# A change to a kernel

A Trainium2 kernel in Tile. Each change is traced through the code before it is run; then its result is given, and at the end why.

## The kernel

This version passes the check below. Parts that the changes do not touch are left out, as marked.

~~~python
import itertools
import math
from contextlib import ExitStack
import concourse.bass as bass
import concourse.tile as tile
from concourse import mybir
from concourse._compat import with_exitstack
F32 = mybir.dt.float32
BF = mybir.dt.bfloat16
I32 = mybir.dt.int32
I16 = mybir.dt.int16
AF = mybir.ActivationFunctionType
OP = mybir.AluOpType
AX = mybir.AxisListType
PSUM = bass.MemoryType.PSUM
# ... lines 16 to 18 left out
P = 128
LN_EPS = 1e-5
BIG = float(2**100)
CH = 7
# ... lines 23 to 28 left out
def chunks(n, size):
    return [(i, min(size, n - i)) for i in range(0, n, size)]
def rows(ap):
    return bass.AP(tensor=ap.tensor, offset=ap.offset, ap=[[0, P], [1, ap.size()]])
# ... lines 33 to 36 left out
        self.tiles = n_tiles(edges, self.nt)
# ... lines 38 to 43 left out
def tile_kernel(ctx, tc, src_ins, out):
    nc = tc.nc
    x_in = src_ins["x"]
    N, D = x_in.shape
    KD = D // P
    NT = -(-N // P)
    NP = NT * P
# ... lines 51 to 53 left out
    dram = ctx.enter_context(tc.tile_pool(name="dram", bufs=1, space=DRAM))
# ... lines 55 to 59 left out
    before = const.tile([P, P], F32, name="before")
    nc.vector.tensor_scalar(before, ji, 0.0, None, op0=OP.is_gt)
# ... lines 62 to 70 left out
    def place(e, src, dst, w, keep):
        C, T, NB = e.cols, e.tiles, e.nt
        full = e.edges // P
        rest = e.edges - full * P
        R = keep.tile([P, C, e.width], F32, name=f"{e.name}_r")
        row = keep.tile([P, C], I32, name=f"{e.name}_row")
        with tc.tile_pool(name=f"{e.name}_p", bufs=1) as p, \
                tc.tile_pool(name=f"{e.name}_ps", bufs=1, space=PSUM) as pp:
# ... lines 79 to 87 left out
            si = load("si", src, I32, 0)
# ... lines 89 to 163 left out
    def load_edges(e, pool):
        T = e.tiles
        si = pool.tile([P, T], I32, name="e_src")
        dl = pool.tile([P, T], F32, name="e_dst")
# ... lines 168 to 170 left out
        with tc.tile_pool(name="e_load", bufs=1) as lp:
# ... lines 172 to 190 left out
        nc.scalar.activation(sd, var, AF.Sqrt, bias=eps)
# ... lines 192 to 247 left out
    def gat(e, H, CD, ACC, NI, tab_a, tab_h):
        DH = H * CD
        W = DH + H
        G = 4
        T = e.tiles
        AW = H if tab_h is not None else W
        AO = AW - H
        with tc.tile_pool(name="gat", bufs=1) as gp:
            si, dl, _, br = load_edges(e, gp)
# ... lines 257 to 262 left out
            with tc.tile_pool(name="gmax", bufs=3) as mp, \
                    tc.tile_pool(name="gmax_ps", bufs=1, space=PSUM) as pp:
                for t0, n in chunks(T, G):
# ... lines 266 to 275 left out
                    at = mp.tile([G * H, P], F32, name="at")
# ... lines 277 to 304 left out
            with tc.tile_pool(name="gsum", bufs=3) as mp, \
                    tc.tile_pool(name="gsum_ps", bufs=2, space=PSUM) as pp:
# ... lines 307 to 341 left out
    def add_biases(gates, n_exp, b2):
        with tc.tile_pool(name="fb", bufs=2) as fp, tc.tile_pool(name="fb_ps", bufs=2, space=PSUM) as pp:
# ... lines 344 to 353 left out
    def ffn(XT, gates, W1, b1, W2, ln):
        n_exp, _, HD = W1.shape
        FC = HD // P
        with tc.tile_pool(name="ff", bufs=2) as fp, tc.tile_pool(name="ff_ps", bufs=3, space=PSUM) as pp:
# ... lines 358 to 365 left out
            for e in range(n_exp):
# ... lines 367 to 370 left out
                for c0, n in chunks(NP, 512):
                    if ln is not None:
# ... lines 373 to 377 left out
                        xs = xe[:, :, :n]
                    else:
                        xs = XT[:, :, c0:c0 + n]
# ... lines 381 to 391 left out
                        py = pp.tile([P, D], F32, name="py")
# ... lines 393 to 397 left out
    def expert_params(p, par_d, pre):
# ... lines 399 to 401 left out
        with nc.allow_non_contiguous_dma(reason="biases along the partitions"):
            parts = []
# ... lines 404 to 412 left out
    def routed_ffn(keep, tab_x, sel, gates, par_d, pre, beside, combine=None, calls=4):
# ... lines 414 to 417 left out
        NT = sel.shape[1]
        NP = NT * P
# ... lines 420 to 429 left out
        with tc.tile_pool(name="rk", bufs=1) as p, tc.tile_pool(name="rkw", bufs=4) as wp, \
                tc.tile_pool(name="rk_ps", bufs=1, space=PSUM) as pp:
# ... lines 432 to 504 left out
        def run_tiles(fp, pp, first, end, beside):
            def start_tile(j):
# ... lines 507 to 515 left out
                bb = fp.tile([P, D], F32, name="bb")
# ... lines 517 to 522 left out
                return pa, w1, w2, bb, xg
# ... lines 524 to 535 left out
            for j in range(first, end):
                pa, w1, w2, bb, _ = ahead.pop(0)
                hs = []
                for f in range(FC):
# ... lines 540 to 544 left out
                    nc.scalar.activation(h, ph, AF.Gelu, bias=pa[:, f:f + 1])
# ... lines 546 to 551 left out
                for i in range(2):
                    py = pp.tile([P, D], F32, name="py")
# ... lines 554 to 556 left out
                    nc.vector.tensor_add(y[:, i, :], py, bb)
                    st = nc.gpsimd.indirect_dma_start(
                        out=tab_y, out_offset=bass.IndirectOffsetOnAxis(ap=so[:, 2 * j + i:2 * j + i + 1], axis=0),
                        in_=y[:, i, :], in_offset=None, bounds_check=2 * NP - 1, oob_is_err=False)
                    tc.declare_no_dep(st.ins, group="tab_y", reason="each place has a row of its own")
                    tc.add_to_no_dep_group("tab_y", st.ins)
                for _ in range(calls):
                    next(beside, None)
            for _ in beside:
# ... lines 566 to 571 stand in the diff
        used = nc.values_load(more[0:1, 0:1], min_val=0, max_val=1,
                              skip_runtime_bounds_check_because="a comparison: 0 or 1")
        with tc.If(used == 1):
# ... lines 575 to 583 stand in the diff
                    for k in range(2):
                        nc.vector.scalar_tensor_tensor(x[:, t - t0], y[:, t - t0, k * D:(k + 1) * D], g2[:, t, k:k + 1],
# ... lines 586 to 591 stand in the diff
    X = None
    def hold_x(pool):
        nonlocal X
        X = pool.tile([P, NT, D], F32, name="X")
    def x_rows(ap):
        for t0, n in chunks(FULL, CH):
            yield ap[t0 * P:(t0 + n) * P].rearrange("(t p) d -> p t d", p=P), X[:, t0:t0 + n, :]
# ... lines 599 to 611 left out
    class Head:
        def __init__(self, pool, t0=0):
# ... lines 614 to 619 left out
            nc.sync.dma_start(self.br, rows(I["L0_ffn_br"]))
# ... lines 621 to 631 left out
        def ffn(self, keep, beside, combine=None, t0=0, calls=4):
            routed_ffn(keep, self.tab_x, self.sel[:, t0:], self.gates[:, t0:], self.par_d, "L0_ffn", beside, combine,
                       calls)
    EARLY = 22
    class EarlyPart:
# ... lines 637 to 739 left out
        def filled(self, mp, zo, base):
            n = self.n
            _, at = nc.values_load_multi_w_load_instructions(
# ... lines 743 to 754 left out
        def beside(self, par, lists):
            for _ in par:
                yield True
            for part in lists:
                with tc.tile_pool(name="srt", bufs=1) as sp, tc.tile_pool(name="srt_ps", bufs=1, space=PSUM) as pp:
                    for _ in part(sp, pp):
                        yield True
            while not self.ready:
                yield True
            with tc.tile_pool(name="ffa", bufs=1) as fp, tc.tile_pool(name="ffa_ps", bufs=2, space=PSUM) as pp:
                yield from self.run(fp, pp)
        def run(self, fp, pp):
# ... lines 767 to 796 left out
            for j in range(self.tiles):
# ... lines 798 to 804 left out
                bb = fp.tile([P, D], F32, name="bb")
# ... lines 806 to 872 left out
    def ffn0():
        with tc.tile_pool(name="f0", bufs=1) as f0:
            head = Head(f0)
            with tc.tile_pool(name="f0w", bufs=2) as lp, \
                    tc.tile_pool(name="f0_ps", bufs=2, space=PSUM) as pp:
                for _ in head.params(lp):
                    pass
                for t0, n in chunks(NT, CH):
                    xt = lp.tile([P, CH, D], F32, name="xt")
# ... lines 882 to 898 left out
        def tile(shape, name):
            return lp.tile([P] + shape, F32, name=f"r_{name}")
# ... lines 901 to 928 left out
    def layer1():
# ... lines 930 to 932 left out
        with tc.tile_pool(name="f1", bufs=1) as f1:
            gates = f1.tile([P, NT, E1], F32, name="gates1")
            with tc.tile_pool(name="g1", bufs=1) as g1:
                ACC = g1.tile([P, NT, D1 + H1], F32, name="ACC1")
                NI = g1.tile([P, NT, 2 * H1], F32, name="NI1")
                with tc.tile_pool(name="l1", bufs=2) as lp, tc.tile_pool(name="l1_ps", bufs=2, space=PSUM) as pp:
# ... lines 939 to 963 left out
                with tc.tile_pool(name="r1", bufs=1) as lp:
# ... lines 965 to 975 left out
            with tc.tile_pool(name="f1x", bufs=1) as fx:
                XT = fx.tile([P, KD, NP], F32, name="XT1")
# ... lines 978 to 980 left out
    def general():
        with ExitStack() as held1:
            keep1 = held1.enter_context(tc.tile_pool(name="keep1", bufs=1))
            with tc.tile_pool(name="gat0", bufs=1) as g0:
# ... lines 985 to 988 left out
                with tc.tile_pool(name="keep0", bufs=1) as keep0:
                    R0, row0 = place(e0, I["src"], I["dst"], I["edge_weight"], keep0)
                    scatter(e0, R0, row0)
                    with tc.tile_pool(name="l0", bufs=2) as lp, \
                            tc.tile_pool(name="l0_ps", bufs=2, space=PSUM) as pp:
# ... lines 994 to 1020 left out
                with tc.tile_pool(name="l0e", bufs=2) as lp:
                    bias = lp.tile([P, D], F32, name="bias", bufs=1)
# ... lines 1023 to 1037 left out
        with tc.tile_pool(name="n1", bufs=1) as n1:
            NE = n1.tile([P, NT * D], F32, name="NE")
            nc.vector.memset(NE, 0.0)
            with tc.tile_pool(name="n1e", bufs=1) as ep, tc.tile_pool(name="n1w", bufs=3) as mp, \
                    tc.tile_pool(name="n1_ps", bufs=4, space=PSUM) as pp:
                si, dl, wt, br = load_edges(e0, ep)
# ... lines 1044 to 1061 left out
            with tc.tile_pool(name="n1o", bufs=2) as lp, tc.tile_pool(name="n1o_ps", bufs=2, space=PSUM) as pp:
                w12 = lp.tile([P, 2, KD, D], F32, name="w12", bufs=1)
                nc.sync.dma_start(w12[:, 0], I["L1_gnn_W1"].rearrange("(k p) f -> p k f", p=P))
                nc.sync.dma_start(w12[:, 1], I["L1_gnn_W2"].rearrange("(k p) f -> p k f", p=P))
                bb = lp.tile([P, 2, D], F32, name="bb", bufs=1)
                nc.sync.dma_start(bb[:, 0], rows(I["L1_gnn_b1"]))
                nc.sync.dma_start(bb[:, 1], rows(I["L1_gnn_b2"]))
                bias = lp.tile([P, D], F32, name="bias", bufs=1)
# ... lines 1070 to 1103 left out
    Q = 8
    class Stream:
        def __init__(self, name, edges, slack, nodes, group=None, runs=False):
# ... lines 1107 to 1117 left out
            self.keep = dram.tile([(self.C * P + 2) * P], BF, name=f"{name}_keep")
# ... lines 1119 to 1153 left out
    def check_stream(s, dst, flag, last_d, dl_d, psum=None, lend=None):
        C, E = s.C, s.edges
        shape = [P, C, P]
        with ExitStack() as held:
# ... lines 1158 to 1195 left out
            at = p.tile(shape, F32, name="at")
# ... lines 1197 to 1228 left out
    def turn_rows(dst, src, C):
        with tc.tile_pool(name="turn_ps", bufs=2, space=PSUM) as pp:
# ... lines 1231 to 1249 left out
        t = pp.tile([P, 2 * P], F32, name="ips")
# ... lines 1251 to 1253 left out
    def one_hots(s, q, mp, ips, dl, oh, dtype=F32):
        t0, n = q * Q, min(Q, s.T - q * Q)
        bl = s.windows(t0, n)
        r = []
        for b, a, m in bl:
            o = mp.tile([P, Q, P], dtype, name="oh", bufs=oh)
            k = (s.wins[b][0] - s.wins[bl[0][0]][0]) // P
            nc.vector.tensor_tensor(o[:, :m], ips[:, None, k * P:(k + 1) * P].to_broadcast([P, m, P]),
                                    dl[:, a:a + m, None].to_broadcast([P, m, P]), op=OP.is_equal)
            r.append((b, a, m, o))
        return r
    def from_first_window(s, dl, p):
        base = p.tile([P, s.C * P], F32, name="base")
        if s.group is None:
            b0, start = s.windows(0, Q)[0][0], 0
            for q in range(-(-s.T // Q) + 1):
                b = s.windows(q * Q, min(Q, s.T - q * Q))[0][0] if q * Q < s.T else None
                if b != b0:
                    nc.gpsimd.memset(base[:, start:s.C * P if b is None else q * Q], float(P * b0))
                    b0, start = b, q * Q
        else:
            nc.gpsimd.memset(base[:, s.T:], 0.0)
            for i, n, first, step in s.runs:
                full = min(n, s.T // s.group - i)
                if full > 0:
                    nc.gpsimd.iota(base[:, i * s.group:(i + full) * s.group], pattern=[[step, full], [0, s.group]],
                                   base=first, channel_multiplier=0, allow_small_or_imprecise_dtypes=True)
                if full < n:
                    nc.gpsimd.memset(base[:, (i + full) * s.group:s.T], float(s.wins[-1][0]))
        nc.vector.tensor_sub(dl, dl, base)
# ... lines 1284 to 1291 left out
        return moves["wide"][:, P - off:2 * P - off]
    def gat_stream(s, H, CD, si, il, dl, tab, NI, early, done, parts=1, beside=None, pe=None):
        DH = H * CD
        W = DH + 2 * H
        T = s.T
        ND = 2 * H
# ... lines 1298 to 1304 stand in the diff
            nid = window_nodes(s, gp)
            nb_d = dram.tile([NP, 3 * ND], BF, name=f"{s.name}_nb") if s.group else None
            nbw, sums_of, ready, moved = {}, {}, [], []
            with tc.tile_pool(name="split", bufs=1) as sp:
                NB = (sp if s.group else gp).tile([P, NT, 3, ND], BF, name="NB")
                r = sp.tile([P, NT, ND], F32, name="r")
# ... lines 1311 to 1315 left out
                if s.group:
# ... lines 1317 to 1319 left out
            if s.group:
                row = pp.tile([P, 4, P], F32, name="zt")
                ips = row[:, 3]
                nc.scalar.copy(ips, iota)
            else:
                ips = place_iota(pp)
            pds = pp.tile([P, 2, Q, 3, ND], F32, name="pd")
            piece, Z, acc, turned, hots, dbs, kfs, ps, ended = {}, {}, {}, {}, {}, {}, {}, {}, []
            items, split = {}, {}
            beside = beside or (lambda *_: False)
# ... lines 1330 to 1339 left out
            def load(q):
                if q % LB == 0:
                    n = min(LB * Q, T - q * Q) * P
                    d = mp.tile([P, LB * Q * P], I16, name="db", bufs=2)
                    nc.sync.dma_start(d[:, :n], s.d16[q * Q * P:q * Q * P + n][None, :].to_broadcast([P, n]))
                    for k in range(LB):
                        dbs[q + k] = d[:, k * Q * P:(k + 1) * Q * P]
                if q % PB == 0:
                    i = q // PB
                    kf = kfs[i] = mp.tile([P, 3 * P + 1], BF, name="kf", bufs=3)
                    nc.sync.dma_start(kf, bass.AP(tensor=s.keep.tensor, offset=s.keep.offset + i * B * P,
                                                  ap=[[P, B], [0, H], [1, 3 * P + 1]]))
            def load_nodes():
                w = gp.tile([P, len(s.wins), 3 * ND], BF, name="nbw")
                for i, n, f, step in s.runs:
                    for a, m in ((0, min(8, n)), (8, n - 8)):
                        if m > 0:
                            nc.sync.dma_start(w[:, i + a:i + a + m], bass.AP(
                                tensor=nb_d.tensor, offset=nb_d.offset + (f + a * step) * 3 * ND,
                                ap=[[3 * ND, P], [step * 3 * ND, m], [1, 3 * ND]]))
                for i in range(len(s.wins)):
# ... lines 1361 to 1367 stand in the diff
                        in_offset=bass.IndirectOffsetOnAxis(ap=si[:, t0 + j:t0 + j + 1], axis=0))
            def turned_hots(q):
                t0, n = span(q)
                db = dbs.pop(q)
                turned[q] = []
                for b, a, m in s.windows(t0, n):
                    o = mp.tile([P, Q * P], BF, name="ot", bufs=3 if s.group else 6)
                    nc.vector.tensor_scalar(o[:, :m * P], db[:, (a - t0) * P:(a - t0 + m) * P], nid[:, b:b + 1], None,
                                            op0=OP.is_equal)
                    turned[q].append((b, a, m, o))
            def node_parts(q):
                t0, n = span(q)
                pd = pds[:, q % 2]
                bl = turned.pop(q)
                for j in range(n):
                    use = [(b, o, t0 + j - a) for b, a, m, o in bl if a <= t0 + j < a + m]
                    for k, (b, o, i) in enumerate(use):
                        nc.tensor.matmul(pd[:, j].rearrange("p s d -> p (s d)"), o[:, i * P:(i + 1) * P],
                                         nbw[b] if s.group else NB[:, b].rearrange("p s d -> p (s d)"),
                                         start=(k == 0), stop=(k == len(use) - 1))
            def scores(q):
                t0, n = span(q)
                pd = pds[:, q % 2]
                g = piece[q]
                nd = mp.tile([P, Q, ND], F32, name="nd")
                nc.vector.tensor_reduce(nd[:, :n], pd[:, :n].rearrange("p j s d -> p j d s"), AX.X, OP.add)
                z = mp.tile([P, Q, H], F32, name="z")
                nc.vector.tensor_add(z[:, :n], g[:, :n, DH:DH + H], nd[:, :n, :H])
                nc.vector.scalar_tensor_tensor(z[:, :n], z[:, :n], 0.2, z[:, :n], op0=OP.mult, op1=OP.max)
                i, o = divmod(t0, B)
                zb = z_of(i)
                nc.vector.tensor_sub(zb[:, 1 + o:1 + o + n, :], z[:, :n], nd[:, :n, H:])
                if o == 0 and i > 0:
                    nc.scalar.copy(Z[i - 1][:, B + 1, :], zb[:, 1, :])
                if o + Q == B and i + 1 < nbatch:
                    nc.scalar.copy(z_of(i + 1)[:, 0, :], zb[:, B, :])
            def turn_scores(i):
                zf = Z.pop(i).rearrange("p t h -> p (t h)")
                zt = row[:, :3] if s.group else pp.tile([P, 3, P], F32, name="zt")
                for k in range(3):
                    nc.tensor.transpose(zt[:, k], zf[:, k * H:k * H + P], ident)
                return zt
            def greatest(i, zt):
                kf = kfs.pop(i)
                R = mp.tile([P, 3 * P], F32, name="R", bufs=once)
                nc.vector.tensor_tensor_scan(R, kf[:, :3 * P], zt.rearrange("p k e -> p (k e)"), 0.0,
                                             op0=OP.mult, op1=OP.max)
                M = mp.tile([P, 2 * P], F32, name="M", bufs=once)
                nc.vector.tensor_tensor_scan(M[:, ::-1], kf[:, 3 * P:P:-1], R[:, 3 * P - 1:P - 1:-1], 0.0,
                                             op0=OP.mult, op1=OP.max)
                d = mp.tile([P, P], F32, name="d", bufs=once)
                nc.vector.tensor_sub(d, zt[:, 1], M[:, :P])
                return d, M
            def turn_back(d, M):
                pz = row[:, :3] if s.group else pp.tile([P, 3, P], F32, name="zt")
                nc.tensor.transpose(pz[:, 0], d, ident)
                nc.tensor.transpose(pz[:, 1], M[:, :P], ident)
                return pz
            def weights(i, pz):
                pb = pz[:, :2].rearrange("p k (t h) -> p k t h", h=H)
                if i == 0:
                    ps[0] = gp.tile([P, B, H], F32, name="pe") if pe is None else pe
                nc.scalar.activation(ps[0], pb[:, 0], AF.Exp)
                pw = mp.tile([P, B, 2 * H], F32, name="pw", bufs=once)
                nc.scalar.activation(pw[:, :, :H], pb[:, 0], AF.Exp)
                nb = min(B, T - i * B)
                nc.vector.tensor_tensor(pw[:, :nb, H:], pb[:, 1, :nb],
                                        il[:, i * B:i * B + nb, None].to_broadcast([P, nb, H]), op=OP.mult)
                for q in range(i * PB, min((i + 1) * PB, npiece)):
                    t0, n = span(q)
                    o = t0 - i * B
                    nc.scalar.copy(piece[q][:, :n, DH:], pw[:, o:o + n])
            def messages(q):
                t0, n = span(q)
                i, o = divmod(t0, B)
                gh = piece[q][:, :n, :DH].rearrange("p n (h c) -> p n h c", h=H)
                nc.vector.tensor_mul(gh, gh, ps[0][:, o:o + n, :, None].to_broadcast([P, n, H, CD]))
                g = piece.pop(q)
                if parts > 1:
                    s3 = split[q] = mp.tile([P, Q, parts, W], BF, name="s3", bufs=3)
                    for k in range(parts):
                        nc.vector.tensor_copy(s3[:, :n, k], g[:, :n])
                        if k + 1 < parts:
                            nc.vector.tensor_sub(g[:, :n], g[:, :n], s3[:, :n, k])
                else:
                    split[q] = g
            def sums(q, part):
                t0, n = span(q)
                g = split[q]
                for b, a, m, oh in hots[q]:
                    if b not in acc:
                        acc[b] = pp.tile([P, parts, W], F32, name="acc", bufs=once)
                        if not s.group:
                            items[b] = early(b, mp)
                    _, lo, hi = s.wins[b]
                    for t in range(a, a + m):
                        if (t - t0 < 2) == (part == 0):
                            m_ = g[:, t - t0, :] if parts == 1 else g[:, t - t0].rearrange("p s w -> p (s w)")
                            nc.tensor.matmul(acc[b].rearrange("p s w -> p (s w)"), oh[:, t - a], m_,
                                             start=(t == lo), stop=(t == hi))
                            if t == hi:
                                ended.append(b)
                if part == 1:
                    hots.pop(q)
                    split.pop(q, None)
            def keep_sums():
                while ended:
                    i = ended.pop(0)
                    t = mp.tile([P, W], F32, name="kept", bufs=2)
                    nc.scalar.copy(t, acc.pop(i).rearrange("p s w -> p (s w)"))
                    moved.append((i, t))
            def move_sums():
                while moved:
                    i, t = moved.pop(0)
                    for b in range(NT):
                        of = s.parts_of(b)
                        if i in of:
                            if b not in sums_of:
                                sums_of[b] = pp.tile([P, W], F32, name="bacc", bufs=2)
                                items[b] = early(b, mp)
# ... lines 1488 to 1490 left out
            with tc.manual_schedule():
                if s.group:
                    load_nodes()
                for q in range(0, 3, LB):
                    load(q)
                for q in range(min(3, npiece)):
                    turned_hots(q)
                for q in range(min(2, npiece)):
                    node_parts(q)
                zts, dMs, pzs = {}, {}, {}
                last, s_, later = max(npiece + LAG, PB * nbatch + 7) + 1, -1, []
# ... lines 1502 to 1536 stand in the diff
                    if 3 <= k + 3 < npiece and k >= 0:
                        turned_hots(k + 3)
                    if at == 1:
                        weights(i, pz)
                    beside()
                    move_sums()
# ... lines 1543 to 1549 stand in the diff
                    if 0 <= q < npiece:
# ... lines 1551 to 1557 stand in the diff
                    if 0 <= q + 1 < npiece:
                        messages(q + 1)
                    beside()
                    if at == 0:
                        dMs[i] = greatest(i, zts.pop(i))
                while s_ < last or later or moved or ready:
                    s_ += 1
                    if s_ < npiece:
                        gathers(s_)
                    if LB * (2 // LB + 1) <= s_ + 3 < npiece:
                        load(s_ + 3)
                    beside()
                    now, later[:] = list(later), []
                    for f, a in now:
                        follow(f(*a))
                    while ready:
                        b = ready.pop(0)
                        follow(done(b, sums_of.pop(b), items.pop(b), mp))
# ... lines 1576 to 1582 stand in the diff
                    pass
    NB = 13
    def sorted_edges(s, sp, pp, si, dst_d):
        e = I["L1_ffn_edge_index"]
        E = s.edges
        F = E // P
        FB = F // P
# ... lines 1590 to 1674 left out
        nc.vector.tensor_single_scalar(b.bitcast(I32), ka, NB, op=OP.arith_shift_right)
# ... lines 1676 to 1704 left out
    def runs_of(s, sp, pp, si, wab, dab):
        E, F = s.edges, Q * P
        npiece = -(-s.T // Q)
# ... lines 1708 to 1726 left out
        for c in range(-(-npiece // P)):
# ... lines 1728 to 1757 left out
            for k, op in enumerate((OP.is_equal, OP.not_equal)):
# ... lines 1759 to 1764 left out
                if k == 0:
# ... lines 1766 to 1778 left out
                    nc.sync.dma_start(dab[:, c * 2 * P:c * 2 * P + 2 * nr], e[:, 0, :nr].rearrange("p r k -> p (r k)"))
                    yield
    def layer1_weights(lp):
# ... lines 1782 to 1784 left out
        nc.sync.dma_start(att[:, 0], rows(I["L1_ffn_att_src"]))
        nc.sync.dma_start(att[:, 1], rows(I["L1_ffn_att_dst"]))
# ... lines 1787 to 1793 left out
    GB = 4
    def dense_ffn(e_pool, fp, fpp, y_d):
# ... lines 1796 to 1800 left out
        w2 = e_pool.tile([P, E1, FC, D], F32, name="w2")
        nc.scalar.dma_start(w2, I["L1_ffn_W2"].rearrange("e (c p) d -> p e c d", p=P))
        bt = e_pool.tile([P, E1, FC], F32, name="bt")
        with nc.allow_non_contiguous_dma(reason="biases along the partitions"):
            nc.scalar.dma_start(bt, I["L1_ffn_b1"].rearrange("e (c p) -> p e c", p=P))
        b2 = e_pool.tile([E1, D], F32, name="b2")
        nc.scalar.dma_start(b2, I["L1_ffn_b2"])
        xts, hs, late, work = {}, {}, [], []
        def room(g):
            if g not in xts:
                xts[g] = fp.tile([P, KD, GB * P], F32, name="xt")
            return xts[g]
        def start(g):
            bl = range(g * GB, min(NT, (g + 1) * GB))
            n = len(bl)
            for e in range(E1 + 1):
                for f in range(FC):
                    if f == FC // 2 and e > 0:
                        for j in range(n):
                            work.append(lambda e=e - 1, j=j: outer(g, e, j))
# ... lines 1821 to 1824 left out
        def inner(g, e, f, n):
            ph = fpp.tile([P, 512], F32, name="pf")
            for k in range(KD):
                nc.tensor.matmul(ph[:, :n], w1[:, e, k, f * P:(f + 1) * P], xts[g][:, k, :n],
                                 start=(k == 0), stop=(k == KD - 1))
            def gelu():
                h = hs[g, e, f] = fp.tile([P, 512], F32, name="h", bufs=FC + FC // 2)
                nc.scalar.activation(h[:, :n], ph[:, :n], AF.Gelu, bias=bt[:, e, f:f + 1])
            late.append(gelu)
        def outer(g, e, j):
# ... lines 1835 to 1839 left out
            def put():
                y = fp.tile([P, D], F32, name="y1", bufs=2)
                nc.scalar.copy(y, py[:, :D])
                nc.sync.dma_start(y_d[g * GB + j, :, e, :], y)
            late.append(put)
        def beside():
            todo = late[:]
            late.clear()
            if work:
                work.pop(0)()
            for f in todo:
                f()
            return bool(work or late)
        return room, start, beside
    def layer1_fast(s1, si, dl1, il1, HN, tab_1, y_d, rest):
        E1 = C1
        W1 = D1 + H1
        with tc.tile_pool(name="g1f", bufs=1) as g1, tc.tile_pool(name="f1w", bufs=2) as fp:
            dl = g1.tile([P, s1.C * P], F32, name="dl1s")
# ... lines 1859 to 1878 left out
            def done(b, acc, hs_, mp):
                a = mp.tile([P, D1 + 2 * H1], F32, name="a24")
                nc.vector.tensor_reduce(a, acc.rearrange("p s w -> p w s"), AX.X, OP.add)
                po = mp.tile([P, H1], F32, name="po")
                nc.scalar.activation(po, a[:, W1:], AF.Exp, scale=-1.0)
                rd = mp.tile([P, H1], F32, name="rd")
                nc.vector.scalar_tensor_tensor(rd, a[:, D1:W1], 1e-16, po, op0=OP.add, op1=OP.add)
                nc.vector.reciprocal(rd, rd)
                def hd(x):
                    return x.rearrange("p (h c) -> p h c", h=H1)
                load_y(b)
                g = b // GB
                if g not in ag:
                    ag[g] = fp.tile([P, GB, D1], F32, name="ag")
                o = mp.tile([P, D1], F32, name="o")
                nc.vector.tensor_mul(hd(o), hd(hs_), po[:, :, None].to_broadcast([P, H1, C1]))
                nc.vector.tensor_add(o, o, a[:, :D1])
                nc.vector.tensor_mul(hd(ag[g][:, b % GB, :]), hd(o), rd[:, :, None].to_broadcast([P, H1, C1]))
                if b == blocks_in(g)[-1]:
                    group(g)
            def group(g):
# ... lines 1900 to 1921 left out
            def beside(flush=False):
                if not rest() and work:
                    work.pop(0)()
                return bool(work)
            gat_stream(s1, H1, C1, si, il, dl, tab_1, NI, early, done, parts=3, beside=beside)
    moves = {}
    def fast(flag_s0, last_d, dl_d):
        s0 = flag_s0
        C = s0.C
        keep = ExitStack()
# ... lines 1932 to 1944 left out
        npiece = -(-s0.T // Q)
        si_d = dram.tile([P, npiece * Q], I32, name="si_d")
        wab_d = dram.tile([2, P, npiece * Q], F32, name="wab_d")
        dab_d = dram.tile([P, npiece * 2], F32, name="dab_d")
# ... lines 1949 to 1953 left out
        with tc.tile_pool(name="gat0f", bufs=1) as g0:
            si = g0.tile([P, C * P], I32, name="si")
            dl = g0.tile([P, C * P], F32, name="dl")
            il = g0.tile([P, C * P], BF, name="il")
            NI = g0.tile([P, NT, 2 * H0], F32, name="NI")
            with tc.tile_pool(name="rows", bufs=1) as p:
# ... lines 1960 to 1974 left out
            with tc.tile_pool(name="l0", bufs=2) as lp, tc.tile_pool(name="l0_ps", bufs=2, space=PSUM) as pp:
# ... lines 1976 to 2004 left out
            bias = g0.tile([P, D], F32, name="bias")
# ... lines 2006 to 2011 left out
            def done(b, acc, hx, mp):
                acc, ends_, hs, x = acc[:, :D], acc[:, D:], hx[:, 0], hx[:, 1]
                po = mp.tile([P, H0], F32, name="po")
                nc.scalar.activation(po, ends_[:, H0:], AF.Exp, scale=-1.0)
                rd = mp.tile([P, H0], F32, name="rd")
                nc.vector.scalar_tensor_tensor(rd, ends_[:, :H0], 1e-16, po, op0=OP.add, op1=OP.add)
                nc.vector.reciprocal(rd, rd)
                o = mp.tile([P, D], F32, name="o")
                def hd(a):
                    return a.rearrange("p (h c) -> p h c", h=H0)
                nc.vector.tensor_mul(hd(o), hd(hs), po[:, :, None].to_broadcast([P, H0, C0]))
                nc.vector.tensor_add(o, o, acc)
                nc.vector.tensor_mul(hd(o), hd(o), rd[:, :, None].to_broadcast([P, H0, C0]))
                nc.vector.tensor_add(o, o, bias)
                nc.vector.scalar_tensor_tensor(x, o, 0.0, x, op0=OP.max, op1=OP.add)
                nc.sync.dma_start(x_d[b * P:(b + 1) * P], x)
                return normed, (b, mp, x) + spread(mp, x)
# ... lines 2029 to 2040 left out
            def normed(b, mp, x, mv, sd):
                xt = mp.tile([P, D], F32, name="xt", bufs=2)
                scaled(mp, xt, x, mv, sd)
                return twice, (b, mp, xt) + spread(mp, xt)
            def twice(b, mp, xt, mv, sd):
# ... lines 2046 to 2050 left out
                return logits, (b, mp, xt, mv, sd, xT)
            def logits(b, mp, xt, mv, sd, xT):
                scaled(mp, xt, xt, mv, sd)
                if b < NA:
                    nc.sync.dma_start(first.tab_x[b * P:(b + 1) * P], xt)
                else:
                    nc.sync.dma_start(head.tab_x[(b - NA) * P:(b + 1 - NA) * P], xt)
# ... lines 2058 to 2062 left out
            def chosen(parts, early_, mp):
                for k, _ in enumerate(parts):
                    if early_ is None or k == 2:
                        return chosen, (parts, early_, mp)
                if early_ is not None:
                    return first.counted, (*early_, mp)
            ends = tuple(min(NA, t + 4) - 1 for t in range(0, NA, 4)) + (NA + (NT - NA) // 2, NT - 6, NT - 1)
            with tc.tile_pool(name="f0h", bufs=1) as hp, tc.tile_pool(name="mix_ps", bufs=1, space=PSUM) as xp:
                mix = xp.tile([P, 4 * P], F32, name="mix")
# ... lines 2072 to 2074 left out
                side = first.beside(par, (lambda sp, pp: sorted_edges(s1, sp, pp, si1, dst1),
                                          lambda sp, pp: runs_of(s0, sp, pp, si_d, wab_d, dab_d),
                                          lambda sp, pp: sorted_ends(s1, sp, pp, dst1, dl1, il1, flag1)))
                turn = itertools.count()
                def beside(flush=False):
                    if not flush and next(turn) % 5 in (1, 3):
                        return True
                    return next(side, None) is not None
                gat_stream(s0, H0, C0, si, il, dl, tab, NI, early, done, beside=beside,
                           pe=mix[:, :P].rearrange("p (b h) -> p b h", h=H0))
        tab_e = dram.tile([NP, D], F32, name="tab_ef")
        x_e = dram.tile([NP, D], F32, name="x_e")
        def as_blocks(a, t0, n):
            return a[t0 * P:(t0 + n) * P].rearrange("(t p) d -> p t d", p=P)
        def combine(fp, t0, n, x):
            t0 += NA
            if x is None:
# ... lines 2092 to 2101 stand in the diff
        tab_1 = dram.tile([NP, D1 + H1], F32, name="tab_1f")
        y_d = dram.tile([NT, P, C1 + 1, D], F32, name="y_d")
# ... lines 2104 to 2123 stand in the diff
                    g = piece.pop(q)
                    at = pp.tile([P, 2, D], F32, name="run")
                    r = [mp.tile([P, D], F32, name=f"run{i}") for i in range(2)]
                    for j in range(Q):
                        for i in range(min(2, j + 1)):
                            w = wab[:, i, q * Q + j:q * Q + j + 1]
                            if j == i:
                                nc.vector.tensor_scalar(at[:, i], g[:, j, :], w, None, op0=OP.mult)
                            else:
                                nc.vector.scalar_tensor_tensor(at[:, i] if j < Q - 1 else r[i], g[:, j, :], w, at[:, i],
                                                               op0=OP.mult, op1=OP.add)
                    oh = mp.tile([P, 2, P], F32, name="oh", bufs=3)
                    for i in range(2):
                        nc.vector.tensor_scalar(oh[:, i], iota, dab[:, 2 * q + i:2 * q + i + 1], None, op0=OP.is_equal)
                    runs[q] = r, oh
                def move(i, kept):
                    whole = []
                    for b in range(NT):
                        of = s0.parts_of(b)
                        if i in of:
                            if b not in sums_of:
# ... lines 2145 to 2147 left out
                                nc.sync.dma_start(e[:, 1], x_e[b * P:(b + 1) * P])
# ... lines 2149 to 2152 left out
                def side(b):
                    em = ems[b][:, 0]
                    sd = mp.tile([P, D], F32, name="sd_")
                    nc.vector.scalar_tensor_tensor(sd, em, 1.0, sums_of.pop(b), op0=OP.add, op1=OP.mult)
# ... lines 2157 to 2169 left out
                    o = mp.tile([P, D], F32, name="on")
# ... lines 2171 to 2182 left out
                def norm(b, o, ss):
# ... lines 2184 to 2193 left out
                    nc.scalar.activation(sd, mv[:, 1:2], AF.Sqrt, bias=eps)
                    return mv, sd
                def next_ln(b, mv, sd):
# ... lines 2197 to 2199 left out
                    nc.vector.tensor_scalar(xl, ems.pop(b)[:, 1], mv[:, 0:1], rs, op0=OP.subtract, op1=OP.mult)
                    return xl
                def next_xt(b, xl):
                    o = b % GB * P
                    transposed(pp, room(b // GB)[:, :, o:o + P], xl, bufs=2)
                def next_h(b):
                    xT = room(b // GB)[:, :, b % GB * P:(b % GB + 1) * P]
# ... lines 2207 to 2211 left out
                    if b % GB == GB - 1 or b == NT - 1:
                        start(b // GB)
                chain = [side, turn_side, dense, leaky, length, norm, next_ln, next_xt, next_h]
                chain = dict(zip(chain, chain[1:]))
                with tc.manual_schedule():
                    after = {}
                    s_ = 0
                    while s_ < npiece + 3 or any(k >= s_ for k in after):
                        if s_ < npiece:
                            g = piece[s_] = mp.tile([P, Q, D], F32, name="g1", bufs=5)
                            for j in range(Q):
# ... lines 2223 to 2229 stand in the diff
                            if i not in acc:
                                acc[i] = pp.tile([P, D], F32, name="acc1")
                            r, oh = runs.pop(q)
                            last = q % 2 == 1 or q == npiece - 1
                            for k in range(2):
                                nc.tensor.matmul(acc[i], oh[:, k], r[k], start=(q % 2 == 0 and k == 0), stop=(last and k == 1))
                            if last:
# ... lines 2237 to 2243 stand in the diff
                                    after.setdefault(s_ + 1, []).append((side, b, ()))
                                continue
                            r = f(b, *args)
# ... lines 2247 to 2253 stand in the diff
                    tc.tile_pool(name="f1_ps", bufs=2, space=PSUM) as fpp:
                HN = ep.tile([P, NT, D1 + 2 * H1], F32, name="HN")
                si = ep.tile([P, C1s * P], I32, name="si1s")
                nc.sync.dma_start(si, si1)
                room, start, beside = dense_ffn(ep, fp, fpp, y_d)
                weighted_sum(room, start, beside, HN)
                then(si, HN, beside)
        v1 = nc.values_load(flag1[0:1, 0:1], min_val=0, max_val=1,
                            skip_runtime_bounds_check_because="a comparison: 0 or 1")
        with tc.If(v1 == 1):
            with_ffn(lambda si, HN, rest: layer1_fast(s1, si, dl1, il1, HN, tab_1, y_d, rest))
        with tc.If(v1 == 0):
            def finish(si, HN, rest):
                while rest():
                    pass
            with_ffn(finish)
            with tc.tile_pool(name="keep1f", bufs=1) as kp:
                R1, row1 = place(e1, I["L1_ffn_edge_index"][0], I["L1_ffn_edge_index"][1], None, kp)
                scatter(e1, R1, row1)
            with tc.tile_pool(name="xg1", bufs=1) as xg:
# ... lines 2274 to 2278 left out
        keep.close()
# ... lines 2280 to 2287 left out
    with tc.If(v == 0):
        with tc.tile_pool(name="xg", bufs=1) as xg:
# ... lines 2290 to 2295 left out
_TRANSPOSED = ("L1_gnn_W1", "L1_gnn_W2")
# ... lines 2297 to 2312 left out
~~~

## The check

Each version is built for the chip and then run in the instruction-level simulator with its race detector on. The run must end, and the outputs must be finite and agree with the reference within bounds. A version can fail by a data race, a semaphore race, a deadlock, NaN or inf, wrong values, a read of memory that it has not written, or a refusal by the build. The simulator fills memory that was never written with NaN and refuses most reads of bytes that still belong to an earlier tile. Tile gives a tile its slot at its first write; tiles of one tag take their slots in the order in which the code first writes them, while other ready work may be reordered; a deadlock over slots is found when the kernel is built.

## Change 1, to the kernel above

~~~diff
--- before.py
+++ after.py
@@ -566,6 +566,11 @@
                 pass
         def ff_pools():
             return tc.tile_pool(name="ff", bufs=3), tc.tile_pool(name="ff_ps", bufs=2, space=PSUM)
+        parts = chunks(NT, CH)
+        xs = ExitStack()
+        if combine is not None:
+            xp = xs.enter_context(tc.tile_pool(name="fx", bufs=len(parts), side="right"))
+            ahead_x = [combine(xp, t0, n, None) for t0, n in parts]
         a, b = ff_pools()
         with a as fp, b as pp:
             run_tiles(fp, pp, 0, TM, beside)
@@ -575,9 +580,9 @@
             a, b = ff_pools()
             with a as fp, b as pp:
                 run_tiles(fp, pp, TM, TT, iter(()))
-        with tc.tile_pool(name="fy", bufs=2) as fp:
-            for t0, n in chunks(NT, CH):
-                x = X[:, t0:t0 + n, :] if combine is None else combine(fp, t0, n, None)
+        with xs, tc.tile_pool(name="fy", bufs=2 if combine is None else 3) as fp:
+            for c, (t0, n) in enumerate(parts):
+                x = X[:, t0:t0 + n, :] if combine is None else ahead_x[c]
                 y = fp.tile([P, CH, 2 * D], F32, name="yy")
                 nc.sync.dma_start(y[:, :n], tab_y[2 * t0 * P:2 * (t0 + n) * P].rearrange("(t p k) d -> p t (k d)", p=P, k=2))
                 for t in range(t0, t0 + n):
@@ -586,6 +591,9 @@
                                                        x[:, t - t0], op0=OP.mult, op1=OP.add)
                 if combine is not None:
                     combine(fp, t0, n, x)
+            if combine is not None:
+                for (t0, n), x in zip(parts, ahead_x):
+                    combine(None, t0, n, x)
     I = src_ins
     e0 = Edges("e0", I["src"].shape[0], N, True, dram)
     e1 = Edges("e1", I["L1_ffn_edge_index"].shape[1], N, False, dram)
@@ -1298,7 +1306,7 @@
         npiece = -(-T // Q)
         PB = B // Q
         nbatch = -(-npiece // PB)
-        AGO, LAG, LB, once = (1, 7, 2, 1) if s.group else (2, 10, PB, 2)
+        AGO, LAG, LB, once = 1, 7, 2, 1 if s.group else 2
         with ExitStack() as st:
             pool = lambda name, bufs, **k: st.enter_context(tc.tile_pool(name=f"{s.name}_{name}", bufs=bufs, **k))
             gp = pool("gs", 1)
@@ -1361,7 +1369,7 @@
                     nbw[i] = w[:, i]
             def gathers(q):
                 t0, n = span(q)
-                g = piece[q] = mp.tile([P, Q, W], F32, name="g", bufs=9 if parts == 1 else 14)
+                g = piece[q] = mp.tile([P, Q, W], F32, name="g", bufs=9 if parts == 1 else 11)
                 for j in range(n):
                     nc.gpsimd.indirect_dma_start(
                         out=g[:, j, :DH + H], out_offset=None, in_=tab,
@@ -1502,35 +1510,6 @@
                 def follow(a):
                     if a is not None:
                         later.append(a)
-                def step_of_both(k, q, i, at):
-                    for part in range(2):
-                        if part == 0 and 0 <= k < npiece:
-                            scores(k)
-                        if part == 0 and 3 <= k + 3 < npiece and k >= 0:
-                            turned_hots(k + 3)
-                        beside()
-                        if 0 <= q < npiece:
-                            sums(q, part)
-                        if part == 0:
-                            if at == 2:
-                                pzs[i] = turn_back(*dMs.pop(i))
-                            if 0 <= k and k + 2 < npiece:
-                                node_parts(k + 2)
-                            if at == 1:
-                                dMs[i] = greatest(i, zts.pop(i))
-                            if 0 <= q + 1 < npiece:
-                                hots[q + 1] = one_hots(s, q + 1, mp, ips, dl, 4, F32 if parts == 1 else BF)
-                    if at == 0:
-                        zts[i] = turn_scores(i)
-                    if at == 3:
-                        weights(i, pzs.pop(i))
-                    beside()
-                    while ended:
-                        b = ended.pop(0)
-                        follow(done(b, acc.pop(b), items.pop(b), mp))
-                    if 0 <= q + 1 < npiece:
-                        messages(q + 1)
-                    beside()
                 def step_of_spans(k, q, i, at):
                     if at == 1:
                         pz = turn_back(*dMs.pop(i))
@@ -1543,7 +1522,7 @@
                     if 0 <= q < npiece:
                         sums(q, 0)
                     if 0 <= q + 1 < npiece:
-                        hots[q + 1] = one_hots(s, q + 1, mp, ips, dl, 3)
+                        hots[q + 1] = one_hots(s, q + 1, mp, ips, dl, 3 if s.group else 4, F32 if parts == 1 else BF)
                     beside()
                     if 0 <= k < npiece:
                         scores(k)
@@ -1551,7 +1530,12 @@
                         sums(q, 1)
                     if 0 <= k and k + 2 < npiece:
                         node_parts(k + 2)
-                    keep_sums()
+                    if s.group:
+                        keep_sums()
+                    else:
+                        while ended:
+                            b = ended.pop(0)
+                            follow(done(b, acc.pop(b), items.pop(b), mp))
                     beside()
                     if at == 0:
                         zts[i] = turn_scores(i)
@@ -1576,7 +1560,7 @@
                     k, q = s_ - AGO, s_ - LAG
                     i = k // PB - 1
                     at = k % PB if 0 <= i < nbatch else None
-                    (step_of_spans if s.group else step_of_both)(k, q, i, at)
+                    step_of_spans(k, q, i, at)
                 while beside(True):
                     pass
                 while beside():
@@ -2092,10 +2076,28 @@
                 x = fp.tile([P, CH, D], F32, name="xc")
                 nc.scalar.dma_start(x[:, :n], as_blocks(x_d, t0, n))
                 return x
-            nc.scalar.dma_start(as_blocks(x_e, t0, n), x[:, :n])
+            if fp is None:
+                nc.scalar.dma_start(as_blocks(x_e, t0, n), x[:, :n])
+                return
             em = fp.tile([P, CH, D], F32, name="em")
             layernorm(fp, em, x[:, :n], n)
             nc.sync.dma_start(as_blocks(tab_e, t0, n), em[:, :n])
+        lists_p = keep.enter_context(tc.tile_pool(name="n1l", bufs=1, side="right"))
+        si = lists_p.tile([P, npiece * Q], I32, name="si8")
+        nc.sync.dma_start(si, si_d)
+        wab = lists_p.tile([P, 2, npiece * Q], F32, name="wab")
+        nc.sync.dma_start(wab, wab_d.rearrange("k p t -> p k t"))
+        dab = lists_p.tile([P, npiece * 2], F32, name="dab")
+        nc.sync.dma_start(dab, dab_d)
+        w12 = lists_p.tile([P, 2, KD, D], F32, name="w12")
+        nc.sync.dma_start(w12[:, 0], I["L1_gnn_W1"].rearrange("(k p) f -> p k f", p=P))
+        nc.sync.dma_start(w12[:, 1], I["L1_gnn_W2"].rearrange("(k p) f -> p k f", p=P))
+        bias = lists_p.tile([P, D], F32, name="bias12")
+        nc.sync.dma_start(bias, rows(I["L1_gnn_b1"]))
+        bb = lists_p.tile([P, D], F32, name="bb12")
+        nc.sync.dma_start(bb, rows(I["L1_gnn_b2"]))
+        nc.vector.tensor_add(bias, bias, bb)
+        lists = si, wab, dab, w12, bias
         with tc.tile_pool(name="early", bufs=2) as yp:
             head.ffn(f0, first.combined(yp, x_d, x_e, tab_e), combine, NA, calls=1)
         chosen_by.close()
@@ -2104,20 +2106,7 @@
         def weighted_sum(room, start, beside, HN):
             with tc.tile_pool(name="n1f", bufs=1) as ep, tc.tile_pool(name="n1fw", bufs=2) as mp, \
                     tc.tile_pool(name="n1f_ps", bufs=1, space=PSUM) as pp:
-                si = ep.tile([P, npiece * Q], I32, name="si8")
-                nc.sync.dma_start(si, si_d)
-                wab = ep.tile([P, 2, npiece * Q], F32, name="wab")
-                nc.sync.dma_start(wab, wab_d.rearrange("k p t -> p k t"))
-                dab = ep.tile([P, npiece * 2], F32, name="dab")
-                nc.sync.dma_start(dab, dab_d)
-                w12 = ep.tile([P, 2, KD, D], F32, name="w12")
-                nc.sync.dma_start(w12[:, 0], I["L1_gnn_W1"].rearrange("(k p) f -> p k f", p=P))
-                nc.sync.dma_start(w12[:, 1], I["L1_gnn_W2"].rearrange("(k p) f -> p k f", p=P))
-                bias = ep.tile([P, D], F32, name="bias12")
-                nc.sync.dma_start(bias, rows(I["L1_gnn_b1"]))
-                bb = ep.tile([P, D], F32, name="bb12")
-                nc.sync.dma_start(bb, rows(I["L1_gnn_b2"]))
-                nc.vector.tensor_add(bias, bias, bb)
+                si, wab, dab, w12, bias = lists
                 wg = layer1_weights(ep)
                 acc, piece, runs, ems, sums_of = {}, {}, {}, {}, {}
                 def sum_runs(q):
@@ -2223,7 +2212,8 @@
                                 gather(g[:, j, :], tab_e, si, s_ * Q + j)
                         if 0 <= s_ - 2 < npiece:
                             sum_runs(s_ - 2)
-                        beside()
+                        rest = beside if s_ < npiece + 2 else lambda: None
+                        rest()
                         q = s_ - 3
                         if 0 <= q < npiece:
                             i = q // 2
@@ -2237,7 +2227,7 @@
                                 kept = mp.tile([P, D], F32, name="kept1", bufs=2)
                                 nc.scalar.copy(kept, acc.pop(i))
                                 after.setdefault(s_ + 1, []).append((move, i, (kept,)))
-                        beside()
+                        rest()
                         for f, b, args in after.pop(s_, []):
                             if f is move:
                                 for b in move(b, *args):
@@ -2247,7 +2237,7 @@
                             r = () if r is None else r if isinstance(r, tuple) else (r,)
                             if f in chain:
                                 after.setdefault(s_ + 1, []).append((chain[f], b, r))
-                        beside()
+                        rest()
                         s_ += 1
         def with_ffn(then):
             with tc.tile_pool(name="f1e", bufs=1) as ep, tc.tile_pool(name="f1o", bufs=2) as fp, \
~~~

### Trace

1. The hunks, in order.
- routed_ffn: new SBUF pool `fx` (`bufs=len(parts)`, right side); all `xc` loads hoisted into `ahead_x`.
- `fy` gets 3 bufs when `combine` is given; the `x_e` stores move to a second loop, `combine(None, ...)`.
- gat_stream constants: the non-group stream goes from AGO 2, LAG 10, LB PB to 1, 7, 2; `once` stays 2.
- tag `g`: 14 to 11 slots for `parts > 1`.
- `step_of_both` removed; both streams run `step_of_spans`.
- `one_hots` gets `oh` bufs 3 or 4 and a dtype; `keep_sums()` only for group, otherwise `done` directly on `acc`.
- `combine` splits on `fp is None`.
- `si8`, `wab`, `dab`, `w12`, `bias12`, `bb12` move to pool `n1l` under `keep`.
- weighted_sum stops calling `beside` from `s_ = npiece + 2`.

2. Constants. `1, 7, 2, 1 if s.group else 2` parses as a tuple whose last item is the conditional, so a group stream keeps (1, 7, 2, 1). Which stream changes? `keep_sums` copies `acc` into `[P, W]`, which fits only `parts == 1`. The s0 `done` slices `acc[:, :D]` in two dimensions, matching `bacc`. The s1 `done` does `acc.rearrange("p s w -> p w s")`, so s1 (`parts=3`) is non-group. `turn_scores` takes `zf[:, k*H:k*H+P]`, so B·H = 128 and PB = 16/H. H1 is left out, so PB is not known. The new schedule is traced for s1.

3. Are the weights written before `messages` reads them? Batch i has `at == 0` at k = PB(i+1). `scores(k)` runs earlier in that step and writes `Z[i][:, B+1, :]` before `turn_scores(i)` pops it. `greatest` ends the step. At the next step `turn_back` and `weights(i)` run, s_ = PB(i+1)+2. `messages(q+1)` for piece p runs at s_ = p+6, after `weights` within a step.
- First piece PB·i needs PB(i+1)+2 ≤ PB·i+6, so PB ≤ 4.
- `ps[0]` is one tile, overwritten by `weights(i+1)` at PB·i+2PB+2. The last piece PB·i+PB−1 is read at PB·i+PB+5, which must be earlier: PB > 3.
- So PB = 4 exactly, meaning H = 4 and B = 32.
The removed schedule gives the same test for s1. Weights ran at s_ = PB(i+1)+5 and messages at p+9. PB+5 ≤ 9 gives PB ≤ 4, and PB+8 < 2PB+5 gives PB > 3. s1 therefore has PB = 4. Trip i=0: weights at 6, messages 0..3 at 6..9; weights(1) at 10, messages(4) at 10, after it in the step. The order holds.

4. Tag `db`, now LB = 2, `bufs=2`. The prologue `range(0, 3, 2)` loads q=0 (pieces 0,1) and q=2 (2,3), then `turned_hots(0..2)`. The loop condition is `2*(1+1)=4 <= s_+3`, so `load(4)` comes at s_=1 and takes the slot of pieces 0,1, both read in the prologue. `turned_hots(3)` runs at k=0, s_=1. `load(6)` at s_=3 takes the slot of 2,3, whose last reader was at s_=1. `turned_hots(k+3)` = piece s_+2 was loaded at s_−1 or before. On an odd last count, `n = min(LB*Q, T-q*Q)*P` covers the span that is read.

5. Tag `kf`, `bufs=3`. Batch 0 loads in the prologue; `load(2)` skips it since 2 % 4 ≠ 0. Batch i loads at s_ = 4i−3 and is read by `greatest(i)` at 4i+5. `kf(3)` at s_=9 needs slot 0, freed at s_=5. `kf(i+3)` is always written at 4i+9, four steps after its slot frees.

6. Tag `g`, 11 slots. Piece p is gathered at s_=p and its last reader is the `s3` copy in `messages(p)` at p+6. At most 7 are live, below 11. `s3` has `bufs=3`: written at p+6, read by `sums(p, 0/1)` at p+7, one live in code order.

7. Tag `oh`, 4 slots, BF for `parts=3`, which matches the BF `s3` operand of the matmul. In the old order `one_hots(q+1)` also sat between `sums(q,0)` and `sums(q,1)`, so the tiles of q and q+1 are live together as before, under the same 4. For `ot` (6 slots), `turned_hots(k+3)` precedes `node_parts(k+2)`: two pieces live, as in the old step. `pds[:, q % 2]`: `scores(k)` reads half k%2 before `node_parts(k+2)` rewrites it.

8. PSUM tags. `zt`: `turn_scores(i)` is written at `at == 0` and read by `greatest` in that step; `turn_back` is written next step and read by `weights` there. At most two are live, and even one slot would serve in code order. `acc` (`bufs=2`): created in `sums(q,0)`, and `done` now runs right after `sums(q,1)` and `node_parts`, still in the same step. The s1 `done` reads `acc` once in `tensor_reduce` and returns None, which `follow` ignores. Live windows per piece are unchanged. `start=(t == lo)` flags are untouched.

9. Loop end. `last = max(npiece+7, 4·nbatch+7)+1`. The last `sums` is at s_ = npiece+6 and the last `weights` at 4·nbatch+2, both inside. ScalarE still mixes `Exp` with leftover `Gelu`; that costs table loads only.

10. `ahead_x`. Each call writes an `xc` tile from `x_d` at once, with one slot per chunk, so no slot wait arises. `x_d` blocks were written by s0's `done` before `head.ffn`. The tiles are written outside `tc.If(used == 1)` and read after it. The beside work `first.combined` handles blocks below NA, while `combine` adds `t0 += NA`. `layernorm(fp, em, x[:, :n], n)` writes `em`; its body is left out. The deferred store reads `x` inside `with xs`, before `fx` closes. `x_e` is read later in weighted_sum, after these stores in code order. With `combine is None`, `xs` is empty and `ahead_x` is never touched.

11. Pool order. `n1l` opens on the right under `keep`; `fx` opens after it and closes first; `keep.close()` comes last. `si_d`, `wab_d`, `dab_d` come from `runs_of` in `side`, flushed by `while beside(True)` at the end of s0's stream, before these loads. The tiles are read in both `If` branches and written in neither. The name `si` in `fast` is rebound after s0's stream has used it; `with_ffn` has its own `si1s`.

12. Space. With D, NT and npiece left out, no total can be formed. `fx` costs len(parts)·7·D·4 bytes; at D=256 that is 7 KiB per chunk. In `fy`, `xc` leaves (−2·7 KiB) while `yy` (14 KiB) and `em` (7 KiB) gain a slot. `n1l` now also lives through `layer1_fast`, where `g` loses 3 slots and `db` shrinks from 32·128·2 = 8 KiB to 4 KiB per slot, 8 KiB freed in total.

13. `rest`. Work left in `work` and `late` stays queued. `finish` drains it with `while rest()`; `layer1_fast`'s `beside` calls `rest()` first. Could `load_y(b)` in `done` precede the `put` that writes `y_d`? Only the last groups' work is deferred, and `beside` runs several times per step from s_=0, one item per call. The last blocks finish near the stream's end, while the first `done` comes no earlier than s_=7. A `ph` held in `late` across the tail keeps one of two `pf` slots, and no `inner` runs meanwhile.

14. Weighing. No printed line shows a certain fault. The riskiest new access is `messages` reading the single `ps[0]` on the shortened schedule. It is closed by PB = 4 and by `weights(i, pz)` standing above `messages(q + 1)` in the step. Remaining risks are SBUF space for `fx` beside `ff`, then an early `y_d` read. The forecast is a pass.

Verdict before the run: it passes the check (chance of passing: 70 in 100).

### Result

The version deadlocked.

~~~text
DeadlockException: Deadlock detected!
Tile xt_39186 (needed by I-39190, InstTensorCopy from kernel.py::209) is waiting for a slot of tag 'xt' (without tag= or offset=, a tile's tag is its name) of pool 'f1o' (bufs=2); all of that tag's slots are held by xt_37526, xt_38767.
If the tiles on a line above must be live at the same time, raise bufs= for their tag or give some of them another tag.
  line 2299, in kernel: with tile.TileContext(nc) as tc:
~~~

## Trying a fix

Tag `xt` of pool `f1o` is the tile that `room(g)` makes for a group of GB = 4 blocks. The message says a third tile, xt_39186, first written by a copy at kernel.py::209 (likely inside `transposed`, from `next_xt`), waits while xt_37526 and xt_38767 hold both slots. A group's readers are the `inner` matmuls, which exist only once `beside` pops them from `work`. Change 1 set `rest` to a no-op from `s_ = npiece + 2`, yet `next_xt` stands seven steps after `side`, so blocks still reach it in the tail. Under `manual_schedule` the third write then precedes the queued reads it must wait for. The repair can emit the jobs of group g-2 before `room(g)` makes its tile. Doing it in `room` keeps the handed-over tail and needs no step count.

~~~diff
--- before.py
+++ after.py
@@ -1791,9 +1791,13 @@
         nc.scalar.dma_start(b2, I["L1_ffn_b2"])
         xts, hs, late, work = {}, {}, [], []
+        passed = set()
         def room(g):
             if g not in xts:
+                while work and g - 1 not in passed:
+                    beside()
                 xts[g] = fp.tile([P, KD, GB * P], F32, name="xt")
             return xts[g]
         def start(g):
+            work.append(lambda: passed.add(g))
             bl = range(g * GB, min(NT, (g + 1) * GB))
             n = len(bl)
~~~

The marker of group g-1 is popped only after every job of group g-2, and an empty `work` proves the same, so two `xt` slots suffice. The extra `beside` calls keep the usual order of `pf`, `h` and `y1`. Up to two groups of jobs still pass into `layer1_fast`; its own `work` waits behind them, so an early `y_d` read could fail next. Five calls per step make that less likely than a pass. Chance of passing: 77 in 100.

The patched version passed the check.

The run confirms that draining in `room` ends the deadlock. It does not prove safety on a chip, where the patched version was not run. The patch cures the fault, giving up part of the deferral. That `inner` calls "exist only once `beside` pops them" guesses at left-out lines. "A group's readers are the `inner` matmuls" leaves out `next_h`, which also takes a slice of `room`. "Empty `work` proves the same" holds only after `start(g-2)`.

## Why change 1 failed

The message and the patched run fit a schedule that keeps the code order under `tc.manual_schedule()`. Readers that would free a slot must therefore be emitted before the write that takes it, if they would otherwise stand behind that write or behind work that waits for it. In the earlier kernel, three `beside()` calls per tail step kept emitting them.

On a chip. The build stops while the instructions are being ordered, so no program exists and nothing reaches a chip.

The trace in hindsight. Step 13 visited the right hunk and closed it too early: "Work left in `work` and `late` stays queued." It followed `y_d` and the `pf` slot held by `ph`, but never listed what the deferred `inner` calls read, and so assumed that deferring them holds no other slot. The backlog size and the number of tail blocks are left out, so certainty was out of reach, but this risk should have ranked first in step 14. "Only the last groups' work is deferred" was also unchecked, since any backlog in `work` is deferred. The early `y_d` read and the SBUF space that step 14 feared did not show in the patched version.

To carry over. When a change stops or delays draining a queue of deferred instructions, list every tile that the queued items read, and count how many new tiles of the same tag are first written before those readers are emitted, against that tag's `bufs`.
